# A change to a kernel

A Trainium2 kernel in Tile for eight cores. Each change is traced through the code before it is run; then its result is given, and at the end why.

## The inputs

From the reference program:

~~~python
kernel_name = 'mk_conv_attn_hybrid_d2_conv_nchw384_bd3b13'
~~~

The reference program's inputs, by name, type and shape, before any split over the cores:

~~~text
x: bfloat16 [8, 384, 32, 32]
L0_conv_norm_w: bfloat16 [384]
L0_conv_in_proj_w: bfloat16 [768, 384]
L0_conv_conv1d_w: bfloat16 [384, 4]
L0_conv_conv1d_b: bfloat16 [384]
L0_conv_x_proj_w: bfloat16 [56, 384]
L0_conv_dt_proj_w: bfloat16 [384, 24]
L0_conv_dt_proj_b: bfloat16 [384]
L0_conv_A_log: bfloat16 [384, 16]
L0_conv_D_param: bfloat16 [384]
L0_conv_out_proj_w: bfloat16 [384, 384]
L0_conv_scale_mod: bfloat16 [1]
L0_conv_dw_w: bfloat16 [384, 3, 3]
L0_conv_dw_b: bfloat16 [384]
L0_conv_res_scale: bfloat16 [1]
L1_attn_Wq: bfloat16 [384, 384]
L1_attn_bq: bfloat16 [384]
L1_attn_Wk: bfloat16 [384, 384]
L1_attn_bk: bfloat16 [384]
L1_attn_Wv: bfloat16 [384, 384]
L1_attn_bv: bfloat16 [384]
L1_attn_Wo: bfloat16 [384, 384]
L1_attn_bo: bfloat16 [384]
L1_ffn_c_fc_1: bfloat16 [1536, 32]
L1_ffn_c_fc_2: bfloat16 [1, 12]
L1_ffn_c_proj_1: bfloat16 [32, 1536]
L1_ffn_c_proj_2: bfloat16 [12, 1]
~~~

## The kernel

This version passes the check below. Parts that the changes do not touch are left out, as marked.

~~~python
from contextlib import ExitStack
import concourse.bass as bass
from concourse import mybir
ACT = mybir.ActivationFunctionType
ALU = mybir.AluOpType
AX = mybir.AxisListType
ET = mybir.EngineType
BF = mybir.dt.bfloat16
F32 = mybir.dt.float32
PSUM = bass.MemoryType.PSUM
C, T, N, R, H = 384, 1024, 16, 24, 6
J = 3
CHUNKS = [(0, 512), (512, 256), (768, 256)]
POSTS = [(0, 256), (256, 256), (512, 256), (768, 128), (896, 128)]
PB = (2, 2, 2)
P0 = "L0_conv_"
EXPLN = "natural_log_exp_and_others"
def input_shard_spec():
    return {"x": (("core_a", "core_b", "hbm"), None, None, None)}
def rev(ap):
    return ap[:, ::-1]
def pipe(items, stages, deep, mark=None):
    n, k = len(items), len(stages)
    held = [None] * n
    if deep:
        for step in range(n + k - 1):
            for s in range(k - 1, -1, -1):
                i = step - s
                if 0 <= i < n:
                    held[i] = stages[s](items[i], held[i])
            yield mark
        return
    for i in range(n):
        held[i] = stages[0](items[i], None)
        if k > 2 and i:
            stages[2](items[i - 1], held[i - 1])
        yield mark
        held[i] = stages[1](items[i], held[i])
        yield
    if k > 2:
        stages[2](items[-1], held[-1])
        yield
class Plan:
    def __init__(self):
        self.clk = {k: 0.0 for k in "VAGP"}
        self.rd = {}
        self.acc = {}
        self.slot = {}
        self.fill = None
        self.m = 0.0
    def reset(self):
        self.__init__()
    def alloc(self, tile, ring, bufs):
        name = tile[:].tensor.name
        ring.append(name)
        self.slot[name] = self.acc.get(ring[-1 - bufs], 0.0) if len(ring) > bufs else 0.0
        return tile
    def cost(self, key, nm, out, ins, n):
        if key == "P":
            return n * 0.53
        if key == "A":
            return n * 0.86 + 70
        if key == "G":
            return n * 2.03 + 60
        if nm == "tensor_tensor_scan":
            return n * 2.13 + 40
        slow = any(a.space == PSUM or a.dtype == F32 for a in [out] + ins)
        return n * (1.05 if slow else 0.56) + 60
    def keep_busy(self, start, a):
        t = max(self.rd.get(v.tensor.name, 0.0) for v in a[1:3])
        if start:
            t = max(t, self.slot.get(a[0].tensor.name, 0.0))
        while t - self.clk["P"] > 150:
            self.fill()
            self.clk["P"] += 80
    def note(self, key, nm, a, k):
        aps = [v for v in list(a) + list(k.values()) if hasattr(v, "tensor") and hasattr(v, "free_size")]
        if not aps or nm == "dma_start":
            self.clk[key] += 60
            return
        out = k["out"] if "out" in k else aps[0]
        ins = [v for v in aps if v is not out]
        n = max(v.free_size() for v in aps) if nm == "reduce_max" else out.free_size()
        t = self.clk[key]
        for v in ins:
            t = max(t, self.rd.get(v.tensor.name, 0.0))
        if key == "P" and k.get("start"):
            t = max(t, self.slot.pop(out.tensor.name, 0.0))
        f = t + self.cost(key, nm, out, ins, n)
        self.clk[key] = f
        self.rd[out.tensor.name] = f + (180 if key == "P" else 120)
        for v in aps:
            self.acc[v.tensor.name] = f + 100
        self.m = max(self.m, f + 150)
class Eng:
    def __init__(self, e, key, plan):
        self.e, self.key, self.plan = e, key, plan
    def __getattr__(self, nm):
        f = getattr(self.e, nm)
        def g(*a, **k):
            if self.key == "P" and self.plan.fill is not None:
                self.plan.keep_busy(k.get("start"), a)
            r = f(*a, **k)
            self.plan.note(self.key, nm, a, k)
            return r
        return g
def kernel(tc, ins, outs):
    nc = tc.nc
    plan = Plan()
    V, A, G, PE = (Eng(e, k, plan) for e, k in ((nc.vector, "V"), (nc.scalar, "A"), (nc.gpsimd, "G"), (nc.tensor, "P")))
    SP = nc.sync
    out = outs[0]
    X = {k: v[tuple(slice(None) for _ in v.shape)] for k, v in ins.items()}
    es, es_bw, es_pro, es_main = ExitStack(), ExitStack(), ExitStack(), ExitStack()
    pool = lambda st, name, bufs=1, **k: st.enter_context(tc.tile_pool(name=name, bufs=bufs, **k))
    con = pool(es, "con")
    dram = pool(es, "dram", 1, space=bass.MemoryType.DRAM)
    bw = pool(es_bw, "bw", 1, side="right")
    main = pool(es_main, "main")
    pro = pool(es_pro, "pro")
    es_ps = ExitStack()
    px = pool(es_ps, "px", 2, space=PSUM, reuse_waits="tile")
    pyp = pool(es_ps, "py", 1, space=PSUM, reuse_waits="tile")
    pm1 = pool(es_ps, "pm1", 2, space=PSUM, reuse_waits="tile")
    where = {k: pro for k in ("win", "xpw", "dtw", "sq")}
    where["dg1"] = main
    where.update({k: bw for k in ("wo_m", "pj1", "fc1", "dww", "dwd", "xpad", "uf", "ub", "dl1", "duT1", "c1d", "upad",
                                  "winT", "xpT", "dtT", "rstd", "rstb", "c1w", "alog", "Dd", "f2", "p2", "hsb", "nwC",
                                  "dtr", "crow", "du")})
    def T_(shape, dt, name):
        return where.get(name, con).tile(shape, dt, name=name)
    H2 = [slice(0, 512), slice(512, 1024)]
    x_sb = T_([128, J, T], BF, "x_sb")
    xin = X["x"][0].rearrange("c h w -> c (h w)").rearrange("(j p) t -> p j t", p=128)
    win = T_([128, 6, C], BF, "win")
    wr = X[P0 + "in_proj_w"].rearrange("(m p) c -> p m c", p=128)
    SP.dma_start(out=win[:, :3, :], in_=wr[:, :3, :])
    A.dma_start(out=x_sb[:, :, H2[1]], in_=xin[:, :, H2[1]])
    def col(name, key, w=1, eng=SP):
        t = T_([128, J, w], BF, name)
        src = X[key]
        if len(src.shape) == 1:
            a = src.rearrange("(j p o) -> p j o", p=128, o=1)
        elif len(src.shape) == 2:
            a = src.rearrange("(j p) k -> p j k", p=128)
        else:
            a = src.rearrange("(j p) a b -> p j (a b)", p=128)
        eng.dma_start(out=t[:], in_=a)
        return t
    normw = col("normw", P0 + "norm_w", 1, G)
    c1w = col("c1w", P0 + "conv1d_w", 4, A)
    c1b = col("c1b", P0 + "conv1d_b", 1, G)
    xpw = T_([56, C], BF, "xpw")
    SP.dma_start(out=xpw[:], in_=X[P0 + "x_proj_w"])
    dtw = col("dtw", P0 + "dt_proj_w", R, A)
    dtb = col("dtb", P0 + "dt_proj_b", 1, SP)
    alog = col("alog", P0 + "A_log", N, A)
    SP.dma_start(out=x_sb[:, :, H2[0]], in_=xin[:, :, H2[0]])
    SP.dma_start(out=win[:, 3:, :], in_=wr[:, 3:, :])
    Dp = col("Dp", P0 + "D_param")
    dww = col("dww", P0 + "dw_w", 9)
    dwb = col("dwb", P0 + "dw_b")
    sc2 = T_([128, 2], BF, "sc2")
    SP.dma_start(out=sc2[:, 0:1], in_=X[P0 + "scale_mod"].rearrange("(a b) -> a b", a=1).broadcast_to([128, 1]))
    SP.dma_start(out=sc2[:, 1:2], in_=X[P0 + "res_scale"].rearrange("(a b) -> a b", a=1).broadcast_to([128, 1]))
    f2 = T_([128, 12], BF, "f2")
    p2 = T_([128, 12], BF, "p2")
    late = {}
    def late_loads():
        late["wo_m"] = col("wo_m", P0 + "out_proj_w", C)
        fc1 = late["fc1"] = T_([128, 12, 32], BF, "fc1")
        SP.dma_start(out=fc1[:], in_=X["L1_ffn_c_fc_1"].rearrange("(m p) i -> p m i", p=128))
        pj1 = late["pj1"] = T_([32, 1536], BF, "pj1")
        SP.dma_start(out=pj1[:], in_=X["L1_ffn_c_proj_1"])
        SP.dma_start(out=f2[:], in_=X["L1_ffn_c_fc_2"].broadcast_to([128, 12]))
        SP.dma_start(out=p2[:], in_=X["L1_ffn_c_proj_2"].rearrange("a b -> b a").broadcast_to([128, 12]))
        for k in ("bq", "bk", "bv", "bo"):
            late[k] = col(k, "L1_attn_" + k)
    Wq, Wk, Wv, Wo = (T_([128, J, C], BF, k) for k in ("Wq", "Wk", "Wv", "Wo"))
    def big_loads():
        for t_, k in ((Wq, "Wq"), (Wk, "Wk"), (Wv, "Wv"), (Wo, "Wo")):
            SP.dma_start(out=t_[:], in_=X["L1_attn_" + k].rearrange("(j p) k -> p j k", p=128))
# ... lines 183 to 185 left out
    eps6 = T_([128, 1], F32, "eps6")
    nwC, c1b_f, dtb_f, dwb_f, bo_f, bk_f, bq_f, hb = (T_([128, J, 1], F32, n) for n in (
        "nwC", "c1b_f", "dtb_f", "dwb_f", "bo_f", "bk_f", "bq_f", "hb"))
    negA = T_([128, J, N], F32, "negA")
    c1d = T_([128, J, 4, 128], BF, "c1d")
    Dd = T_([128, J, 1, 128], BF, "Dd")
    dwd = T_([128, J, 9, 128], BF, "dwd")
    rsd = T_([128, J, 128], BF, "rsd")
    upad = T_([128, J, T + 6], BF, "upad")
    xpad = T_([128, J, 34, 34], BF, "xpad")
    sz = T_([128, J, T], BF, "sz")
    uf = T_([128, J, T], BF, "uf")
    ub = T_([128, J, T], BF, "ub")
    dl = [T_([128, J, T], F32, "dl%d" % d) for d in range(2)]
    duT = [T_([128, 8, C], BF, "duT%d" % d) for d in range(2)]
    Bt = [T_([128, 8, N], F32, "Bt%d" % d) for d in range(2)]
    cdram = [dram.tile([N, T], BF, name="cdram%d" % d) for d in range(2)]
    winT = T_([128, J, 2 * C], BF, "winT")
    xpT = T_([128, J, 56], BF, "xpT")
    dtT = T_([R, C], BF, "dtT")
    rstd = T_([128, 512], F32, "rstd")
    rstb = T_([128, T], BF, "rstb")
    ybs = T_([128, J, T], BF, "ybs")
    woT = T_([128, J, C], BF, "woT")
    RT = T_([128, 2, C], BF, "RT")
# ... lines 211 to 217 left out
    hsb = T_([128, N], BF, "hsb")
# ... lines 219 to 224 left out
    xn = lambda j, hf: xpad[:, j, 1 + hf * 16:17 + hf * 16, 1:33]
    def mkdiag(dst, src, w):
        G.affine_select(out=dst, in_=src[:, :, None].broadcast_to([128, w, 128]),
                        pattern=[[0, w], [-1, 128]], base=0, channel_multiplier=1,
                        compare_op=ALU.is_equal, fill=0.0)
    turn1 = [0]
    def pm(dt=F32, w=512, both=False):
        turn1[0] += 1
        if both and turn1[0] % 2:
            t_ = px.tile([128, 1024], F32, name="xp", tag="xp")
            return t_[:, :w] if dt == F32 else t_[:].bitcast(BF)[:, :w]
        return pm1.tile([128, w], dt, name="pm", tag="pm")
    def in_proj(m, hf, b=False):
        ps = pm(both=b)
        for j in range(J):
            PE.matmul(ps[:, :512], winT[:, j, m * 128:(m + 1) * 128], x_sb[:, j, H2[hf]],
                      start=(j == 0), stop=(j == J - 1))
        return ps
    def in_ev(m, hf, ps):
        V.tensor_tensor(upad[:, m, 3 + hf * 512:515 + hf * 512], ps[:, :512], rstd[:], ALU.mult)
    def ms(hf):
        V.tensor_tensor(sq, x_sb[:, :, H2[hf]], x_sb[:, :, H2[hf]], ALU.mult)
        ss = pm()
        for j in range(J):
            PE.matmul(ss[:], ones[:], sq[:, j, :], start=(j == 0), stop=(j == J - 1))
        A.activation(rstd[:], ss[:], ACT.Ln, bias=eps6[:], scale=1.0 / C)
        A.activation(rstd[:], rstd[:], ACT.Exp, scale=-0.5)
    def conv(d, m, hf, b=False):
        ps = pm(both=b)
        for k in range(4):
            o = hf * 512 + (k if d == 0 else 6 - k)
            PE.matmul(ps[:, :512], c1d[:, m, k, :], upad[:, m, o:o + 512], start=(k == 0), stop=(k == 3))
        return ps
    def xproj(u, hf):
        ps = pm()
        for j in range(J):
            PE.matmul(ps[:56, :], xpT[:, j, :], u[:, j, H2[hf]], start=(j == 0), stop=(j == J - 1))
        return ps
    def xp_ev(d, hf, ps, e1, e2):
        e1(dtr[:, H2[hf]], ps[32:56, :])
        e2(crow[:, H2[hf]], ps[:16, :])
        SP.dma_start(out=cdram[d][:, H2[hf]], in_=crow[:, H2[hf]])
    def bproj(u, hf):
        ps = pm()
        for c in range(4):
            for j in range(J):
                o = hf * 512 + c * 128
                PE.matmul(ps[:, c * N:(c + 1) * N], u[:, j, o:o + 128], xpT[:, j, 16:32],
                          start=(j == 0), stop=(j == J - 1))
        return ps
    def b_ev(d, hf, ps, e):
        e(Bt[d][:, hf * 4:hf * 4 + 4, :].rearrange("p c n -> p (c n)"), ps[:, :4 * N])
    def dtproj(j, hf, b=False):
        ps = pm(both=b)
        PE.matmul(ps[:, :512], dtT[:, j * 128:(j + 1) * 128], dtr[:, H2[hf]], start=True, stop=True)
        return ps
    def du_tr(d, u, j, hf, eng, cp):
        du = bw.tile([128, 512], BF, name="du", tag="du", bufs=2)
        eng.tensor_tensor(du[:], dl[d][:, j, H2[hf]], u[:, j, H2[hf]], ALU.mult)
        yield
        tp = pm(BF, 1024)
        for c in range(4):
            PE.transpose(tp[:, c * 128:(c + 1) * 128], du[:, c * 128:(c + 1) * 128], ident[:])
        yield
        cp(duT[d][:, hf * 4:hf * 4 + 4, j * 128:(j + 1) * 128], tp[:, :512].rearrange("p (c e) -> p c e", c=4))
        yield
    LOOKB = 3
    gmb = [False]
    t_py = [None]
# ... lines 294 to 299 left out
    G.affine_select(out=ident[:], in_=ident[:], pattern=[[-1, 128]], base=0, channel_multiplier=1,
                    compare_op=ALU.is_equal, fill=0.0)
# ... lines 302 to 311 left out
    for j in range(J):
# ... lines 313 to 317 left out
        else:
            (A.activation(winT[:, j, :C], tp[:, :C], ACT.Copy, scale=nwC[:, j, :]) if j == 1 else
             V.tensor_scalar(winT[:, j, :C], tp[:, :C], nwC[:, j, :], None, ALU.mult))
    ms(1)
    pss = [in_proj(m, 1, True) for m in range(J)]
# ... lines 323 to 327 left out
    tq = tp[:, :C].rearrange("p (j e) -> p j e", j=J)
    A.copy(xpT[:, :, 0:16], tq[:, :, 40:56])
    A.copy(xpT[:, :, 16:32], tq[:, :, 24:40])
    A.copy(xpT[:, :, 32:56], tq[:, :, 0:24])
    V.tensor_copy(dtb_f[:], dtb[:])
    tp = pm(BF, 1024, True)
    for j in range(J):
        PE.transpose(tp[:R, j * 128:(j + 1) * 128], dtw[:, j, :], ident[:])
    V.tensor_copy(dtT[:], tp[:R, :C])
    for m in range(J):
        ps = conv(1, m, 1, True)
        A.activation(ub[:, m, H2[1]], ps[:, :512], ACT.Silu, bias=c1b_f[:, m, :])
    xp_ev(1, 1, xproj(ub, 1), V.tensor_copy, A.copy)
    bps = bproj(ub, 1)
    for j in range(J):
        ps = dtproj(j, 1, True)
        A.activation(dl[1][:, j, H2[1]], ps[:, :512], ACT.Softplus, bias=dtb_f[:, j, :])
        if j == 0:
            b_ev(1, 1, bps, V.tensor_copy)
            for _ in du_tr(1, ub, 0, 1, V, V.tensor_copy):
                pass
    A.preload_act_table_set(EXPLN)
    A.activation(negA[:], alog[:], ACT.Exp)
    V.tensor_scalar(negA[:], negA[:], -1.0, None, ALU.mult)
    def dg_block(nb, hf):
        for c in range(hf * 4, hf * 4 + 4):
            mkdiag(dg1[:, c, nb * 4:nb * 4 + 4, :], Bt[1][:, c, nb * 4:nb * 4 + 4], 4)
    dg_block(0, 1)
    es_pro_open = [True]
    dAp = hp = cbp = None
    class Tb:
        def __init__(s, j, n, t0, L):
            s.j, s.n, s.t0, s.L = j, n, t0, L
            s.ts = slice(t0, t0 + L)
        def feedA(s):
            s.dA = dAp.tile([128, s.L], F32, name="dA", tag="dA")
            A.activation(s.dA[:], dl[1][:, s.j, s.ts], ACT.Exp, scale=negA[:, s.j, s.n:s.n + 1])
        def feedC(s):
            s.cb = cbp.tile([128, s.L], BF, name="cb", tag="cb")
            SP.dma_start(out=s.cb[:], in_=cdram[1][s.n:s.n + 1, s.ts].broadcast_to([128, s.L]))
        def feedP(s):
            s.xp = px.tile([128, 1024], F32, name="xp", tag="xp")
            for c in range(s.L // 128):
                PE.matmul(s.xp[:, c * 128:(c + 1) * 128], duT[1][:, s.t0 // 128 + c, s.j * 128:(s.j + 1) * 128],
                          dg1[:, s.t0 // 128 + c, s.n, :], start=True, stop=True)
        def scan(s):
            s.h = hp.tile([128, s.L], BF, name="h", tag="h")
            init = hsb[:, s.n:s.n + 1] if s.j == 0 and s.t0 == 0 else 0.0
            V.tensor_tensor_scan(rev(s.h[:]), rev(s.dA[:]), rev(s.xp[:, :s.L]), init, ALU.mult, ALU.add)
        def ymul(s, eng):
            s.pr = hp.tile([128, s.L], BF, name="pr", tag="pr")
            eng.tensor_tensor(s.pr[:], s.h[:], s.cb[:], ALU.mult)
            if s.j == 0 and s.t0:
                A.copy(hsb[:, s.n:s.n + 1], s.h[:, 0:1])
        def yred(s):
            if s.n == 0 and s.t0 + s.L == T:
                t_py[0] = pyp.tile([128, T], F32, name="py", tag="py")
            py = t_py[0]
            for o in range(0, s.L, 512):
                PE.matmul(py[:, s.t0 + o:s.t0 + o + 512], ident[:], s.pr[:, o:o + 512], start=s.n == 0, stop=False)
            if s.n == N - 1 and s.t0 == 0:
                for q in H2:
                    PE.matmul(py[:, q], Dd[:, s.j, 0, :], ub[:, s.j, q], start=False, stop=False)
                    PE.matmul(py[:, q], Dd[:, s.j, 0, :], uf[:, s.j, q], start=False, stop=True)
                A.copy(ybs[:, s.j, :], py[:])
    def bg_lo():
        V.tensor_copy(rstb[:, H2[1]], rstd[:])
        ms(0)
        yield
        V.tensor_copy(rstb[:, H2[0]], rstd[:])
        for m in range(J):
            ps = in_proj(m, 0)
            yield
            in_ev(m, 0, ps)
            if m == 0:
                dg_block(1, 1)
        for m in range(J):
            ps = conv(1, m, 0)
            yield
            A.activation(ub[:, m, H2[0]], ps[:], ACT.Identity, bias=c1b_f[:, m, :])
        dg_block(2, 1)
        yield
        gmb[0] = True
        A.activation(ub[:, :, H2[0]], ub[:, :, H2[0]], ACT.Silu)
        A.preload_act_table_set(EXPLN)
        gmb[0] = False
        yield
        ps = xproj(ub, 0)
        pb = bproj(ub, 0)
        yield
        xp_ev(1, 0, ps, A.copy, A.copy)
        b_ev(1, 0, pb, A.copy)
        yield
        for j in range(J):
            ps = dtproj(j, 0)
            yield
            A.activation(dl[1][:, j, H2[0]], ps[:], ACT.Identity, bias=dtb_f[:, j, :])
        dg_block(3, 1)
        yield
        gmb[0] = True
        A.activation(dl[1][:, :, H2[0]], dl[1][:, :, H2[0]], ACT.Softplus)
        A.preload_act_table_set(EXPLN)
        gmb[0] = False
        yield
        dg_block(0, 0)
        yield from du_tr(1, ub, 0, 0, V, A.copy)
        mark["lo"] = True
        for nb in range(1, 4):
            dg_block(nb, 0)
            yield
            yield
        late_loads()
        for j in (1, 2):
            for hf in (1, 0):
                yield from du_tr(1, ub, j, hf, V, A.copy)
            mark[j] = True
    def bg_rest():
        tz = bw.tile([128, J, 128], BF, name="tz")
        for m in range(J, 2 * J):
            tp = pm(BF, 1024)
            for j in range(J):
                PE.transpose(tp[:, j * 128:(j + 1) * 128], win2[:, m - J, j * 128:(j + 1) * 128], ident[:])
            yield
            for j in range(J):
                A.activation(winT[:, j, m * 128:(m + 1) * 128], tp[:, j * 128:(j + 1) * 128], ACT.Copy,
                             scale=nwC[:, j, :])
        for j in range(J):
            mkdiag(Dd[:, j, :, :], Dp[:, j, :], 1)
        V.tensor_tensor(dww[:], dww[:], nwC[:].broadcast_to([128, J, 9]), ALU.mult)
        for j in range(J):
            for hf in range(2):
                V.tensor_tensor(xn(j, hf), x32(x_sb[:, j, H2[hf]]), x32(rstb[:, H2[hf]]), ALU.mult)
            yield
            mkdiag(dwd[:, j], dww[:, j, :], 9)
        V.tensor_scalar(hb[:], dwb[:], 0.5, None, ALU.mult)
        for m in range(J):
            for hf in range(2):
                ps = pm()
                for j in range(J):
                    PE.matmul(x32(ps[:]), winT[:, j, C + m * 128:C + (m + 1) * 128], xn(j, hf),
                              start=(j == 0), stop=(j == J - 1))
                yield
                A.copy(sz[:, m, H2[hf]], ps[:])
                ps = conv(0, m, hf)
                yield
                A.activation(uf[:, m, H2[hf]], ps[:], ACT.Identity, bias=c1b_f[:, m, :])
        yield
        gmb[0] = True
        A.activation(uf[:], uf[:], ACT.Silu)
        A.preload_act_table_set(EXPLN)
        gmb[0] = False
        mark["uf"] = True
        yield
        yield
        yield
        gmb[0] = True
        A.activation(sz[:], sz[:], ACT.Silu)
        A.preload_act_table_set(EXPLN)
        gmb[0] = False
        yield
        for j in range(J):
            for hf in range(2):
                ps = pm()
                for kk in range(9):
                    dy, dx = kk // 3, kk % 3
                    PE.matmul(x32(ps[:]), dwd[:, j, kk, :],
                              xpad[:, j, hf * 16 + dy:hf * 16 + dy + 16, dx:dx + 32],
                              start=(kk == 0), stop=(kk == 8))
                    if kk == 4:
                        yield
                yield
                A.activation(th[:, j, H2[hf]], ps[:], ACT.Identity, bias=hb[:, j, :], scale=0.5)
        G.tensor_tensor(cs[:], sc2[:, 0:1], sc2[:, 1:2], ALU.mult)
        r2 = bw.tile([128, J, 1], F32, name="r2")
        V.tensor_scalar(r2[:], nwC[:], sc2[:, 1:2], 0.5, ALU.mult, ALU.mult)
        for j in range(J):
            V.tensor_scalar(rsd[:, j, :], ident[:], r2[:, j, :], None, ALU.mult)
        yield
        gmb[0] = True
        A.activation(th, th, ACT.Tanh)
        A.preload_act_table_set(EXPLN)
        gmb[0] = False
        yield
        yield
        for j in range(J):
            for hf in range(2):
                s = H2[hf]
                V.tensor_tensor(x32(th[:, j, s]), x32(th[:, j, s]), xn(j, hf), ALU.mult)
                yield
                ps = pm()
                PE.matmul(ps[:], rsd[:, j, :], th[:, j, s], start=True, stop=False)
                PE.matmul(x32(ps[:]), rsd[:, j, :], xn(j, hf), start=False, stop=False)
                PE.matmul(ps[:], ident[:], x_sb[:, j, s], start=False, stop=True)
                yield
                A.copy(x_sb[:, j, s], ps[:])
        for hf in range(2):
            ps = xproj(uf, hf)
            pb = bproj(uf, hf)
            yield
            xp_ev(0, hf, ps, A.copy, A.copy)
            b_ev(0, hf, pb, A.copy)
        yield
        for j in range(J):
            for hf in range(2):
                ps = dtproj(j, hf)
                yield
                A.activation(dl[0][:, j, H2[hf]], ps[:], ACT.Identity, bias=dtb_f[:, j, :])
        yield
        gmb[0] = True
        A.activation(dl[0][:], dl[0][:], ACT.Softplus)
        A.preload_act_table_set(EXPLN)
        gmb[0] = False
        yield
        for j in range(J):
            for hf in range(2):
                yield from du_tr(0, uf, j, hf, V, A.copy)
        big_loads()
        wo_m, fc1, pj1 = late["wo_m"], late["fc1"], late["pj1"]
        for a, n in ((late["bo"], bo_f), (late["bk"], bk_f)):
            V.tensor_copy(n[:], a[:])
        V.tensor_scalar(bq_f[:], late["bq"][:], 0.125, None, ALU.mult)
        for m_, sg_ in ((mts, 1), (mst, -1)):
# ... lines 550 to 552 left out
        yield
        for k, src in enumerate((f2, p2)):
            A.copy(RT[:, k, :].rearrange("p (a b) -> p a b", b=12), src[:, None, :].broadcast_to([128, 32, 12]))
            G.affine_select(out=RT[:, k, :], in_=RT[:, k, :], pattern=[[1, C]], base=0, channel_multiplier=-12,
# ... lines 557 to 560 left out
        for j in range(J):
            tp = pm(BF, 1024)
            for o in range(J):
                PE.transpose(tp[:, o * 128:(o + 1) * 128], wo_m[:, o, j * 128:(j + 1) * 128], ident[:])
            yield
            A.activation(woT[:, j, :], tp[:, :C], ACT.Copy, scale=cs[:])
# ... lines 567 to 574 left out
        for q in range(2):
            tp = pm(BF, 1024)
            for m in range(6):
                PE.transpose(tp[:32, m * 128:(m + 1) * 128], fc1[:, q * 6 + m, :], ident[:])
            yield
            A.copy(fcT[:32, q * 768:(q + 1) * 768], tp[:32, :768])
        tp = pm(BF, 1024)
        for m in range(12):
            PE.transpose(tp[:, m * 32:(m + 1) * 32], pj1[:, m * 128:(m + 1) * 128], ident[:32, :32])
        yield
        A.copy(pjT[:, :, :32], tp[:, :384].rearrange("p (m i) -> p m i", m=12))
        pb = pm()
        for m in range(J):
            for j in range(J):
                PE.matmul(pb[:, m:m + 1], Wo[:, j, m * 128:(m + 1) * 128], late["bv"][:, j, :],
                          start=(j == 0), stop=(j == J - 1))
        yield
        V.tensor_tensor(bo2[:].rearrange("p j o -> p (j o)"), pb[:, :J],
                        bo_f[:].rearrange("p j o -> p (j o)"), ALU.add)
    mark = {}
    win2 = bw.tile([128, J, C], BF, name="win2")
    G.tensor_copy(win2[:], win[:, 3:, :]) if False else SP.dma_start(out=win2[:], in_=wr[:, 3:, :])
    es_pro.close()
    dAp = pool(es_main, "dAp", LOOKB + 1)
    hp = pool(es_main, "hp", 3)
    cbp = pool(es_main, "cbp", 5)
    def bg_all():
        yield from bg_lo()
        yield from bg_rest()
    bg = bg_all()
    tb = [Tb(0, n, 512, 512) for n in range(N)] + [Tb(0, n, 0, 512) for n in range(N)]
    tb += [Tb(j, n, 0, T) for j in (1, 2) for n in range(N)]
    nb_ = len(tb)
    def need(k):
        t = tb[k]
        while (t.j == 0 and t.t0 == 0 and "lo" not in mark) or (t.j and t.j not in mark):
            if next(bg, "end") == "end":
                break
    nA = nC = 0
    for i in range(-1, nb_ + 2):
        while nA < nb_ and nA <= i + (1 if gmb[0] else LOOKB):
            need(nA)
            tb[nA].feedA()
            nA += 1
        while nC < nb_ and nC <= i + 2:
            tb[nC].feedC()
            nC += 1
        if i + 1 < nb_:
            tb[i + 1].feedP()
        if 0 <= i < nb_:
            tb[i].scan()
        if 1 <= i <= nb_:
            tb[i - 1].ymul(V if (i - 1) % (2 if i <= 16 else 5) == 1 else G)
        if i >= 2:
            if tb[i - 2].n == N - 1 and tb[i - 2].t0 == 0:
                while "uf" not in mark:
                    next(bg)
            tb[i - 2].yred()
        if 0 <= i < nb_:
            for _ in range(PB[0] if i < 16 else PB[1] if i < 32 else PB[2]):
                if next(bg, "end") == "end":
                    mark.setdefault("end", i)
    print("BG end", mark.get("end"), nb_)
    for _ in bg:
        pass
    es_sched.close()
    es_ps.close()
    es_main.close()
    es_bw.close()
    es_sc = ExitStack()
    wk = pool(es, "wk", 1, reuse_waits="tile")
    banks = {}
    for k, n_ in (("a", 1), ("s", 1), ("x", 1), ("r", 1)):
        banks[k] = [(pool(es, "pm_" + k, 1, space=PSUM, reuse_waits="tile"), "pm_" + k, 1)]
    px = pool(es_sc, "px2", 3, space=PSUM, reuse_waits="tile")
    pyp = pool(es_sc, "py2", 1, space=PSUM, reuse_waits="tile")
    rings, turn = {}, {}
    def pm(k="s", dt=F32, w=512):
        turn[k] = turn.get(k, -1) + 1
        p, tag, n_ = banks[k][turn[k] % len(banks[k])]
        return plan.alloc(p.tile([128, w], dt, name=tag, tag=tag), rings.setdefault(tag, []), n_)
    def deep(k):
        return len(banks[k]) > 1
    def W_(shape, dt, name, bufs=1):
        return wk.tile(shape, dt, name=name, tag=name, bufs=bufs)
    hst = W_([128, J, N], BF, "hst")
    vx = W_([128, 8, H, 65], BF, "vx")
    qz = W_([97, H, T], BF, "qz")
    ctx = W_([128, J, T], BF, "ctx")
    gt = ybs
    kz = W_([97, H, T], BF, "kz")
    mb_ = [W_([128, 8], BF, "mb%d" % i) for i in range(2)]
    class Stream:
        def __init__(s, name, gen):
            s.name, s.gen, s.fin, s.blocked, s.last = name, gen, 0.0, False, None
        def pull(s):
            plan.m = 0.0
            r = next(s.gen, "end")
            s.fin = max(s.fin, plan.m)
            s.last = "sync" if r == "sync" else None
            return r
    streams = []
    SLACK = {None: 1500, "sync": 200}
    def unblock(t):
        for o in streams:
            if o.blocked:
                o.blocked, o.fin = False, max(o.fin, t)
    def step():
        c = [s for s in streams if not s.blocked and (not gm[0] or s.name == "P")]
        if not fin[0]:
            v = plan.clk["V"]
            if plan.clk["A"] - 2500 > v or plan.clk["P"] - 1500 > v:
                return False
            c = [s for s in c if s.fin - SLACK[s.last] <= v]
        if not c:
            return False
        s = min(c, key=lambda s: s.fin + (1000 if s.name == "P" else 0))
        r = s.pull()
        if r == "wait":
            s.blocked = True
            return True
        if r == "end":
            streams.remove(s)
        unblock(s.fin)
        return True
    fin, gm, now, pend = [False], [False], [0], []
    def evac(dst, src, scale=None, bias=None):
        n_ = dst.free_size()
        if plan.clk["V"] + n_ * 1.05 + (60 if fin[0] else 3000) < plan.clk["A"] + n_ * 0.86 + 70:
            if bias is None and scale is None:
                V.tensor_copy(dst, src)
            elif bias is None:
                V.tensor_scalar(dst, src, scale, None, ALU.mult)
            elif scale is None:
                V.tensor_scalar(dst, src, bias, None, ALU.add)
            else:
                V.tensor_scalar(dst, src, scale, bias, ALU.mult, ALU.add)
            return
        if bias is None:
            A.activation(dst, src, ACT.Copy, scale=1.0 if scale is None else scale)
        else:
            A.activation(dst, src, ACT.Identity, bias=bias, scale=1.0 if scale is None else scale)
    def evac_r(dst, src, L, m, ts, bias=None):
        ps, plain = src
        if not plain:
            evac(dst, ps[:, :L], None, bias)
        elif bias is None:
            V.tensor_tensor(dst, ps[:, :L], x_sb[:, m, ts], ALU.add)
        else:
            V.scalar_tensor_tensor(dst, ps[:, :L], bias, x_sb[:, m, ts], ALU.add, ALU.add)
    def layernorm(src, L, res, kb, q):
        xc = W_([128, J, L], BF, "xc" + q)
        xh = W_([128, J, L], BF, "xh" + q)
        nm = W_([128, L], BF, "nm" + q)
        rs = W_([128, L], BF, "rs" + q)
        lv = W_([128, L], F32, "lv" + q)
        ps = pm(kb)
        for j in range(J):
            PE.matmul(ps[:, :L], ones[:], src[:, j, :], start=(j == 0), stop=(j == J - 1))
        yield
        A.activation(nm[:], ps[:, :L], ACT.Copy, scale=-1.0 / C)
        yield "sync"
        V.tensor_tensor(xc[:], src, nm[:, None, :].broadcast_to([128, J, L]), ALU.add)
        V.tensor_tensor(xh[:], xc[:], xc[:], ALU.mult)
        yield
# ... lines 740 to 752 left out
        ts = slice(t0, t0 + L)
        def mm(m, _):
            ps = pm("r")
            for j in range(J):
                PE.matmul(ps[:, :L], woT[:, j, m * 128:(m + 1) * 128], gt[:, j, ts], start=(j == 0),
                          stop=fin[0] and j == J - 1)
            if not fin[0]:
                PE.matmul(ps[:, :L], ident[:], x_sb[:, m, ts], start=False, stop=True)
            return ps, fin[0]
# ... lines 762 to 778 left out
        def pevac(it, ps):
            kind, m = it
            if kind == "v":
                evac(vx[:, t0 // 128 + m, :, :64], ps[:, :C].rearrange("p (h e) -> p h e", h=H))
                return
            for hh in range(2):
                p = slice(hh * 64, hh * 64 + 64)
                if kind == "k":
                    evac(kz[:64, 2 * m + hh, ts], ps[p, :L], None, bk_f[p, m, :])
                else:
                    evac(qz[:64, 2 * m + hh, ts], ps[p, :L], 0.125, bq_f[p, m, :])
        yield from pipe([("k", 0), ("q", 0), ("k", 1), ("q", 1), ("k", 2), ("q", 2)]
                        + [("v", c) for c in range(L // 128)], [proj, pevac], deep("r"))
    def maxi(b):
        S = 128 * b + 128
# ... lines 794 to 798 left out
        def sc(it, _):
            h, pc, s0, s1, lastp = it
            ps = pm("x")
            if lastp:
                PE.matmul(ps[:, s1 - s0 - 128:s1 - s0], ident[:], mts[:], start=True, stop=False,
                          skip_group_check=True)
            PE.matmul(ps[:, :s1 - s0], qz[:96, h, q_], kz[:96, h, s0:s1],
                      start=not lastp, stop=True, skip_group_check=True)
            return ps
        def rmax(it, ps):
            h, pc, s0, s1, lastp = it
            V.reduce_max(mx[:, h, pc:pc + 1], ps[:, :s1 - s0], axis=AX.X)
            if lastp and h == H - 1:
                if np_ == 2:
                    V.tensor_tensor(mx[:, :, 0], mx[:, :, 0], mx[:, :, 1], ALU.max)
                V.tensor_scalar(mb[:, :H], mx[:, :, 0], -1.0, None, ALU.mult)
# ... lines 815 to 827 left out
        def st(it, _):
            h, s0, s1 = it
            ps = pm()
            for sb in range(s0, s1):
                d_ = ps[:, (sb - s0) * 128:(sb - s0 + 1) * 128]
                dgl = sb == nsb - 1
                if dgl:
                    PE.matmul(d_, ident[:], mst[:], start=True, stop=False, skip_group_check=True)
                PE.matmul(d_, kz[:, h, sb * 128:(sb + 1) * 128], qz[:, h, q_],
                          start=not dgl, stop=True, skip_group_check=True)
            return ps
        def ex(it, ps):
            h, s0, s1 = it
            w = (s1 - s0) * 128
            pt = W_([128, 512], BF, "pt", 3)
            A.activation(pt[:, :w], ps[:, :w], ACT.Exp)
            return pt
        def pv(it, pt):
            h, s0, s1 = it
            if not hold:
                hold.append(pm("a"))
            for sb in range(s0, s1):
                PE.matmul(hold[0][:, h * 65:h * 65 + 65], pt[:, (sb - s0) * 128:(sb - s0 + 1) * 128], vx[:, sb, h, :],
                          start=(h == 0 and sb == 0), stop=(h == H - 1 and sb == nsb - 1), skip_group_check=True)
# ... lines 852 to 867 left out
    def post(t0, L, kp):
        ts = slice(t0, t0 + L)
        def wo(m, _):
            ps = pm(kp)
            for j in range(J):
                PE.matmul(ps[:, :L], Wo[:, j, m * 128:(m + 1) * 128], ctx[:, j, ts], start=(j == 0),
                          stop=fin[0] and j == J - 1)
            if not fin[0]:
                PE.matmul(ps[:, :L], ident[:], x_sb[:, m, ts], start=False, stop=True)
            return ps, fin[0]
# ... lines 878 to 891 left out
        def up(m):
            ps = pm(kp)
            for a in range(gp):
                PE.matmul(ps[:, a * L:(a + 1) * L], fcT[:, (gp * m + a) * 128:(gp * m + a + 1) * 128], xr[:],
                          start=True, stop=True)
            return ps
        n_ = 12 // gp
        gm[0] = True
        nb = 2 if deep(kp) else 1
# ... lines 901 to 920 left out
        def dn(m, _):
            ps = pm(kp)
            PE.matmul(ps[:, :L], RT[:, 1, m * 128:(m + 1) * 128], pr[:], start=True, stop=fin[0])
            if not fin[0]:
                PE.matmul(ps[:, :L], ident[:], x_sb[:, m, ts], start=False, stop=True)
            return ps, fin[0]
# ... lines 927 to 934 left out
        def stores():
            for q in range(8):
                SP.dma_start(out=out[q].rearrange("c h w -> c (h w)").rearrange("(j p) t -> p j t", p=128)[:, :, ts],
                             in_=every[:, q, :].rearrange("p (j t) -> p j t", j=J))
        if fin[0]:
            stores()
        else:
# ... lines 942 to 945 left out
    def s_R():
        yield from fills()
        for t0, L in CHUNKS:
            for o in range(0, L, 256):
                w = min(256, L - o)
                while st_["gt"] < (t0 + L) // 128 or lock[0] == "P":
                    yield "wait"
                lock[0] = "R"
# ... lines 954 to 956 left out
                yield
        if fin[0]:
            banks["p"].append(banks["r"].pop())
            idle = pm("r")
            plan.fill = lambda: nc.tensor.matmul(idle[:, :128], ident[:], ones[:], start=True, stop=True,
                                                 skip_group_check=True)
    def s_X():
        for b in range(8):
            while st_["r"] <= b:
                yield "wait"
            yield from maxi(b)
            st_["x"] = b + 1
            yield
    def s_S():
        for b in range(8):
            while st_["x"] <= b:
                yield "wait"
            yield from attn(b)
            st_["s"] = b + 1
            yield
    def s_P():
        for t0, L in POSTS:
            while st_["s"] < (t0 + L) // 128 or (not fin[0] and lock[0] == "R"):
                yield "wait"
            kp = "p" if fin[0] else "r"
            if kp == "r":
                lock[0] = "P"
            yield from post(t0, L, kp)
            if kp == "r":
                lock[0] = None
            yield
    dgs_ = {}
    LOOKA = 5
    def mkdg(ci):
        t0, L = CHUNKS[ci]
        dgs_[ci] = [W_([128, N, 128], BF, "dgf", 8) for _ in range(L // 128)]
        w = 4 if ci == 0 else N
        for n0 in range(0, N, w):
            for c in range(L // 128):
                mkdiag(dgs_[ci][c][:, n0:n0 + w, :], Bt[0][:, t0 // 128 + c, n0:n0 + w], w)
    class Grp:
        def __init__(s, ci, j, n0):
            s.ci, s.j, s.n0 = ci, j, n0
            s.t0, s.L = CHUNKS[ci]
            s.G = 512 // s.L
        def feedA(s):
            L, G_ = s.L, s.G
            s.cb = W_([128, G_, L], BF, "cb", 7)
            SP.dma_start(out=s.cb[:], in_=cdram[0][s.n0:s.n0 + G_, s.t0:s.t0 + L][None].broadcast_to([128, G_, L]))
            s.dA = W_([128, G_, L], F32, "dA", LOOKA + 1)
            for i in range(G_):
                A.activation(s.dA[:, i, :], dl[0][:, s.j, s.t0:s.t0 + L], ACT.Exp,
                             scale=negA[:, s.j, s.n0 + i:s.n0 + i + 1])
        def feedP(s):
            L, G_ = s.L, s.G
            s.xp = plan.alloc(px.tile([128, G_, L], F32, name="xp", tag="xp"), rings.setdefault("xp", []), 3)
            for i in range(G_):
                for c in range(L // 128):
                    PE.matmul(s.xp[:, i, c * 128:(c + 1) * 128],
                              duT[0][:, s.t0 // 128 + c, s.j * 128:(s.j + 1) * 128],
                              dgs_[s.ci][c][:, s.n0 + i, :], start=True, stop=True)
        def scan(s):
            s.h = W_([128, s.G, s.L], BF, "h", 4)
            for i in range(s.G):
                init = hst[:, s.j, s.n0 + i:s.n0 + i + 1] if s.ci else 0.0
                V.tensor_tensor_scan(s.h[:, i, :], s.dA[:, i, :], s.xp[:, i, :], init, ALU.mult, ALU.add)
        def ymul(s):
            s.pr = W_([128, s.G, s.L], BF, "pr", 3)
            (V if s.ci == 0 and s.n0 % 6 == 5 else G).tensor_tensor(s.pr[:], s.h[:], s.cb[:], ALU.mult)
            if s.ci + 1 < len(CHUNKS):
                A.copy(hst[:, s.j, s.n0:s.n0 + s.G], s.h[:, :, s.L - 1])
        def yred(s):
            L, ts = s.L, slice(s.t0, s.t0 + s.L)
            if s.n0 == 0:
                t_py[0] = pyp.tile([128, L], F32, name="py", tag="py")
                PE.matmul(t_py[0][:], ident[:], ybs[:, s.j, ts], start=True, stop=False)
            lastg = s.n0 + s.G == N
            for i in range(s.G):
                PE.matmul(t_py[0][:], ident[:], s.pr[:, i, :], start=False, stop=lastg and i == s.G - 1)
            if lastg:
                V.tensor_tensor(gt[:, s.j, ts], t_py[0][:], sz[:, s.j, ts], ALU.mult)
                if s.j == J - 1:
                    st_["gt"] = (s.t0 + L) // 128
                    unblock(plan.clk["V"])
    def fills():
        for h in range(H):
            A.activation(qz[64:96, h, :], x_sb[64:96, 0, :], ACT.Copy, scale=0.0)
            yield
            yield
        for h in range(H):
            A.activation(kz[64:96, h, :], x_sb[64:96, 0, :], ACT.Copy, scale=0.0)
            yield
            yield
            A.activation(kz[96:97, h, :], x_sb[96:97, 0, :], ACT.Copy, scale=0.0, bias=1.0)
            yield
            yield
    streams += [Stream(n_, g_()) for n_, g_ in (("R", s_R), ("X", s_X), ("S", s_S), ("P", s_P))]
    with tc.manual_schedule(engines={ET.PE, ET.DVE, ET.Activation, ET.Pool}):
        A.preload_act_table_set(EXPLN)
        mkdg(0)
        V.memset(vx[:, :, :, 64:65], 1.0)
        groups = [Grp(ci, j, n0) for ci in range(len(CHUNKS)) for j in range(J)
                  for n0 in range(0, N, 512 // CHUNKS[ci][1])]
        plan.reset()
        LOOK, LAG = 2, 2
        nextA = 0
        ng = len(groups)
        seen = {}
        for i in range(-LOOK, ng + LAG):
            while nextA < ng and nextA <= i + (1 if gm[0] else LOOKA):
                groups[nextA].feedA()
                nextA += 1
            if i + LOOK < ng:
                groups[i + LOOK].feedP()
            if 0 <= i < ng:
                g_ = groups[i]
                g_.scan()
                seen[g_.ci] = seen.get(g_.ci, 0) + 1
                if seen[g_.ci] == 8 and g_.ci + 1 < len(CHUNKS):
                    mkdg(g_.ci + 1)
            if 1 <= i <= ng:
                groups[i - 1].ymul()
            if LAG <= i:
                groups[i - LAG].yred()
            if 0 <= i < ng:
                now[0] = i
                while pend and pend[0][0] <= i:
                    pend.pop(0)[1]()
                while step():
                    pass
                if i + 1 == ng or groups[i + 1].ci != groups[i].ci:
                    print("PULLS", groups[i].ci, st_)
        for _, f in pend:
            f()
# ... lines 1091 to 1094 left out
    banks["p"] = [(pool(es_f, "pf_p", 1, space=PSUM, reuse_waits="tile"), "pf_p", 1)]
    fin[0] = True
    unblock(0.0)
    with tc.manual_schedule(engines={ET.PE, ET.DVE, ET.Activation, ET.Pool}):
        while step():
            pass
    assert not streams
    es_f.close()
    es.close()
~~~

## The check

Each version is built for the chip and then run in the instruction-level simulator with its race detector on. The run must end, and the outputs must be finite and agree with the reference within bounds. A version can fail by a data race, a semaphore race, a deadlock, NaN or inf, wrong values, a read of memory that it has not written, or a refusal by the build. The simulator fills memory that was never written with NaN and refuses most reads of bytes that still belong to an earlier tile. Tile gives a tile its slot at its first write; tiles of one tag take their slots in the order in which the code first writes them, while other ready work may be reordered; a deadlock over slots is found when the kernel is built.

## Change 1, to the kernel above

~~~diff
--- before.py
+++ after.py
@@ -12,7 +12,6 @@
 J = 3
 CHUNKS = [(0, 512), (512, 256), (768, 256)]
 POSTS = [(0, 256), (256, 256), (512, 256), (768, 128), (896, 128)]
-PB = (2, 2, 2)
 P0 = "L0_conv_"
 EXPLN = "natural_log_exp_and_others"
 def input_shard_spec():
@@ -47,6 +46,7 @@
         self.acc = {}
         self.slot = {}
         self.fill = None
+        self.col = 0.53
         self.m = 0.0
     def reset(self):
         self.__init__()
@@ -57,7 +57,7 @@
         return tile
     def cost(self, key, nm, out, ins, n):
         if key == "P":
-            return n * 0.53
+            return n * self.col
         if key == "A":
             return n * 0.86 + 70
         if key == "G":
@@ -124,8 +124,8 @@
     pm1 = pool(es_ps, "pm1", 2, space=PSUM, reuse_waits="tile")
     where = {k: pro for k in ("win", "xpw", "dtw", "sq")}
     where["dg1"] = main
-    where.update({k: bw for k in ("wo_m", "pj1", "fc1", "dww", "dwd", "xpad", "uf", "ub", "dl1", "duT1", "c1d", "upad",
-                                  "winT", "xpT", "dtT", "rstd", "rstb", "c1w", "alog", "Dd", "f2", "p2", "hsb", "nwC",
+    where.update({k: bw for k in ("wo_m", "pj1", "fc1", "dww", "dwd", "xpad", "ub", "dl1", "duT1", "c1d", "upad",
+                                  "winT", "xpT", "dtT", "rstd", "rstb", "c1w", "alog", "f2", "p2", "hsb", "nwC",
                                   "dtr", "crow", "du")})
     def T_(shape, dt, name):
         return where.get(name, con).tile(shape, dt, name=name)
@@ -387,27 +387,24 @@
                 PE.matmul(py[:, s.t0 + o:s.t0 + o + 512], ident[:], s.pr[:, o:o + 512], start=s.n == 0, stop=False)
             if s.n == N - 1 and s.t0 == 0:
                 for q in H2:
-                    PE.matmul(py[:, q], Dd[:, s.j, 0, :], ub[:, s.j, q], start=False, stop=False)
-                    PE.matmul(py[:, q], Dd[:, s.j, 0, :], uf[:, s.j, q], start=False, stop=True)
+                    PE.matmul(py[:, q], Dd[:, s.j, 0, :], ub[:, s.j, q], start=False, stop=True)
                 A.copy(ybs[:, s.j, :], py[:])
     def bg_lo():
         V.tensor_copy(rstb[:, H2[1]], rstd[:])
         ms(0)
-        yield
+        yield "sync"
         V.tensor_copy(rstb[:, H2[0]], rstd[:])
         for m in range(J):
             ps = in_proj(m, 0)
-            yield
+            yield "sync"
             in_ev(m, 0, ps)
-            if m == 0:
-                dg_block(1, 1)
         for m in range(J):
             ps = conv(1, m, 0)
             yield
             A.activation(ub[:, m, H2[0]], ps[:], ACT.Identity, bias=c1b_f[:, m, :])
-        dg_block(2, 1)
         yield
         gmb[0] = True
+        plan.clk["A"] += 2500
         A.activation(ub[:, :, H2[0]], ub[:, :, H2[0]], ACT.Silu)
         A.preload_act_table_set(EXPLN)
         gmb[0] = False
@@ -422,20 +419,17 @@
             ps = dtproj(j, 0)
             yield
             A.activation(dl[1][:, j, H2[0]], ps[:], ACT.Identity, bias=dtb_f[:, j, :])
-        dg_block(3, 1)
         yield
         gmb[0] = True
+        plan.clk["A"] += 2500
         A.activation(dl[1][:, :, H2[0]], dl[1][:, :, H2[0]], ACT.Softplus)
         A.preload_act_table_set(EXPLN)
         gmb[0] = False
         yield
-        dg_block(0, 0)
         yield from du_tr(1, ub, 0, 0, V, A.copy)
         mark["lo"] = True
-        for nb in range(1, 4):
-            dg_block(nb, 0)
-            yield
-            yield
+        for j in range(J):
+            mkdiag(Dd[:, j, :, :], Dp[:, j, :], 1)
         late_loads()
         for j in (1, 2):
             for hf in (1, 0):
@@ -451,8 +445,6 @@
             for j in range(J):
                 A.activation(winT[:, j, m * 128:(m + 1) * 128], tp[:, j * 128:(j + 1) * 128], ACT.Copy,
                              scale=nwC[:, j, :])
-        for j in range(J):
-            mkdiag(Dd[:, j, :, :], Dp[:, j, :], 1)
         V.tensor_tensor(dww[:], dww[:], nwC[:].broadcast_to([128, J, 9]), ALU.mult)
         for j in range(J):
             for hf in range(2):
@@ -473,6 +465,7 @@
                 A.activation(uf[:, m, H2[hf]], ps[:], ACT.Identity, bias=c1b_f[:, m, :])
         yield
         gmb[0] = True
+        plan.clk["A"] += 2500
         A.activation(uf[:], uf[:], ACT.Silu)
         A.preload_act_table_set(EXPLN)
         gmb[0] = False
@@ -481,6 +474,7 @@
         yield
         yield
         gmb[0] = True
+        plan.clk["A"] += 2500
         A.activation(sz[:], sz[:], ACT.Silu)
         A.preload_act_table_set(EXPLN)
         gmb[0] = False
@@ -504,6 +498,7 @@
             V.tensor_scalar(rsd[:, j, :], ident[:], r2[:, j, :], None, ALU.mult)
         yield
         gmb[0] = True
+        plan.clk["A"] += 2500
         A.activation(th, th, ACT.Tanh)
         A.preload_act_table_set(EXPLN)
         gmb[0] = False
@@ -512,6 +507,8 @@
         for j in range(J):
             for hf in range(2):
                 s = H2[hf]
+                if j + hf == 0:
+                    yield "sync"
                 V.tensor_tensor(x32(th[:, j, s]), x32(th[:, j, s]), xn(j, hf), ALU.mult)
                 yield
                 ps = pm()
@@ -534,6 +531,7 @@
                 A.activation(dl[0][:, j, H2[hf]], ps[:], ACT.Identity, bias=dtb_f[:, j, :])
         yield
         gmb[0] = True
+        plan.clk["A"] += 2500
         A.activation(dl[0][:], dl[0][:], ACT.Softplus)
         A.preload_act_table_set(EXPLN)
         gmb[0] = False
@@ -588,7 +586,7 @@
             for j in range(J):
                 PE.matmul(pb[:, m:m + 1], Wo[:, j, m * 128:(m + 1) * 128], late["bv"][:, j, :],
                           start=(j == 0), stop=(j == J - 1))
-        yield
+        yield "sync"
         V.tensor_tensor(bo2[:].rearrange("p j o -> p (j o)"), pb[:, :J],
                         bo_f[:].rearrange("p j o -> p (j o)"), ALU.add)
     mark = {}
@@ -601,7 +599,19 @@
     def bg_all():
         yield from bg_lo()
         yield from bg_rest()
+    class Stream:
+        def __init__(s, name, gen):
+            s.name, s.gen, s.fin, s.blocked, s.last = name, gen, 0.0, False, None
+        def pull(s):
+            plan.m = 0.0
+            r = next(s.gen, "end")
+            s.fin = max(s.fin, plan.m)
+            s.last = "sync" if r == "sync" else None
+            return r
     bg = bg_all()
+    bgs = Stream("B", bg)
+    plan.reset()
+    plan.col = 0.7
     tb = [Tb(0, n, 512, 512) for n in range(N)] + [Tb(0, n, 0, 512) for n in range(N)]
     tb += [Tb(j, n, 0, T) for j in (1, 2) for n in range(N)]
     nb_ = len(tb)
@@ -610,6 +620,13 @@
         while (t.j == 0 and t.t0 == 0 and "lo" not in mark) or (t.j and t.j not in mark):
             if next(bg, "end") == "end":
                 break
+    done = {(0, 1)}
+    def diags(k):
+        t = tb[min(k, nb_ - 1)]
+        q = (t.n // 4, 0 if t.t0 == 0 else 1)
+        if q not in done and (q[1] or "lo" in mark) and not t.j:
+            done.add(q)
+            dg_block(*q)
     nA = nC = 0
     for i in range(-1, nb_ + 2):
         while nA < nb_ and nA <= i + (1 if gmb[0] else LOOKB):
@@ -620,21 +637,28 @@
             tb[nC].feedC()
             nC += 1
         if i + 1 < nb_:
+            need(i + 1)
+            diags(i + 1)
             tb[i + 1].feedP()
         if 0 <= i < nb_:
             tb[i].scan()
         if 1 <= i <= nb_:
-            tb[i - 1].ymul(V if (i - 1) % (2 if i <= 16 else 5) == 1 else G)
+            t = tb[i - 1]
+            tg = max(plan.clk["G"], plan.rd.get(t.h[:].tensor.name, 0.0)) + 2.05 * t.L
+            t.ymul(V if tg > plan.clk["V"] + 0.9 * tb[min(i, nb_ - 1)].L else G)
+        diags(i + 4)
         if i >= 2:
-            if tb[i - 2].n == N - 1 and tb[i - 2].t0 == 0:
-                while "uf" not in mark:
-                    next(bg)
             tb[i - 2].yred()
         if 0 <= i < nb_:
-            for _ in range(PB[0] if i < 16 else PB[1] if i < 32 else PB[2]):
-                if next(bg, "end") == "end":
-                    mark.setdefault("end", i)
-    print("BG end", mark.get("end"), nb_)
+            while "end" not in mark:
+                v, room = plan.clk["V"], 0.45 * tb[i].L
+                if max(bgs.fin - (50 if bgs.last else room), plan.clk["P"] - room, plan.clk["A"] - 1500,
+                       plan.clk["G"] - 2500) > v:
+                    break
+                if bgs.pull() == "end":
+                    mark["end"] = i
+    print("PULLS BG end", mark.get("end"), nb_)
+    plan.col = 0.53
     for _ in bg:
         pass
     es_sched.close()
@@ -664,15 +688,6 @@
     gt = ybs
     kz = W_([97, H, T], BF, "kz")
     mb_ = [W_([128, 8], BF, "mb%d" % i) for i in range(2)]
-    class Stream:
-        def __init__(s, name, gen):
-            s.name, s.gen, s.fin, s.blocked, s.last = name, gen, 0.0, False, None
-        def pull(s):
-            plan.m = 0.0
-            r = next(s.gen, "end")
-            s.fin = max(s.fin, plan.m)
-            s.last = "sync" if r == "sync" else None
-            return r
     streams = []
     SLACK = {None: 1500, "sync": 200}
     def unblock(t):
@@ -1001,7 +1016,7 @@
             s.G = 512 // s.L
         def feedA(s):
             L, G_ = s.L, s.G
-            s.cb = W_([128, G_, L], BF, "cb", 7)
+            s.cb = W_([128, G_, L], BF, "cb", 6)
             SP.dma_start(out=s.cb[:], in_=cdram[0][s.n0:s.n0 + G_, s.t0:s.t0 + L][None].broadcast_to([128, G_, L]))
             s.dA = W_([128, G_, L], F32, "dA", LOOKA + 1)
             for i in range(G_):
@@ -1030,6 +1045,7 @@
             if s.n0 == 0:
                 t_py[0] = pyp.tile([128, L], F32, name="py", tag="py")
                 PE.matmul(t_py[0][:], ident[:], ybs[:, s.j, ts], start=True, stop=False)
+                PE.matmul(t_py[0][:], Dd[:, s.j, 0, :], uf[:, s.j, ts], start=False, stop=False)
             lastg = s.n0 + s.G == N
             for i in range(s.G):
                 PE.matmul(t_py[0][:], ident[:], s.pr[:, i, :], start=False, stop=lastg and i == s.G - 1)
~~~

### Trace

1. Hunks in order.
- `PB` is deleted. `Plan` gains `self.col = 0.53`, used in `cost`.
- `uf` and `Dd` leave the `bw` key list, so `T_` places them in `con`.
- `Tb.yred` drops the `Dd` × `uf` matmul into `py`; the `ub` one now carries `stop=True`.
- `bg_lo` loses every `dg_block` call, has some yields become `yield "sync"`, and adds 2500 to `plan.clk["A"]`. The `Dd` diagonals now follow `mark["lo"] = True`.
- `bg_rest` loses its `Dd` loop and gets more sync yields and clock additions.
- `Stream` moves earlier; `bgs`, `plan.reset()`, `plan.col = 0.7`, `done` and `diags` are added.
- The main loop calls `need(i + 1)` and `diags`, picks the `ymul` engine by clocks, drops the `uf` wait and pulls the background adaptively.
- Phase 2: tag `cb` goes from 7 slots to 6, and `Grp.yred` gains a `Dd` × `uf` matmul into `py2`.

2. Names. The printed use of `PB` is the replaced loop. `plan.reset()` runs `__init__`, which sets `col`, then 0.7 is stored. `Stream.pull` needs only `plan`. `t.h[:].tensor.name` is the form `alloc` already uses on a tile; `t.h` exists, since `scan` of i-1 was emitted one trip earlier. At i = nb_ = 64, `tb[min(i, nb_ - 1)]` is `tb[63]`. The consumers of `bg` compare with `"end"` or ignore the value, so a yielded `"sync"` is harmless.

3. Space. `uf` is 3·1024·2 = 6144 bytes per partition and `Dd` 3·128·2 = 768. In phase 1 `con` gains 6912 and `bw` loses 6912 while both are open: the total stands. In phase 2 `bw` is closed, so growth is 6912, less one `cb` slot of 512·2 = 1024: 5888 net. The full sum cannot be formed, because allocations of `con` and `wk` sit in left-out lines. Some of the large ones (`dgf` 32768, `qz` and `kz` 12288 each, `dA` 12288, `dl0` 12288) come to 81920, under the roughly 208 KiB the Trainium skill gives in "SBUF — State Buffer", but the rest is not summed here. A residual risk stays.

4. Are the `dg1` blocks all written before `feedP` reads them? `done` starts with (0,1), and `dg_block(0, 1)` precedes the loop. `tb[0..15]` have t0 = 512. At i = 0, `diags(i + 4)` gives k = 4, q = (1,1), emitted; `tb[4].feedP()` comes at i = 3. Likewise (2,1) at i = 4 and (3,1) at i = 8. For `tb[16]`, q = (0,0) needs "lo". At i = 13 the `feedA` loop reaches nA = 16 and `need(16)` drives the generator until "lo". Then `diags(17)` at i = 13 emits (0,0), and `feedP` of 16 is at i = 15. (1,0), (2,0), (3,0) follow at k = 20, 24, 28. Even were the early call skipped, `diags(i + 1)` stands directly before `feedP`. `tb[32..63]` read all eight blocks, all written by then; `not t.j` stops further emission. The source `Bt[1]` for half 0 is written by `b_ev(1, 0, pb, A.copy)`, before "lo". No hole here.

5. Is `Dd` written before its first read? That read is `tb[31].yred()` at i = 33. Between `mark["lo"] = True` and the `mkdiag(Dd...)` loop there is no yield, so whoever sees "lo" has also seen `Dd` emitted. "lo" is forced by i = 13. `Dp` is loaded in the prologue. The ordering is settled.

6. The `py` group in phase 1. For j = 0, n = 0, each half opens with `start=s.n == 0`, 512 columns, one bank each. At n = 15, t0 = 0, both halves get `Dd` × `ub` with `start=False, stop=True`, then `A.copy(ybs...)`. Both halves of `ub` passed Silu before "lo". Removing the `while "uf" not in mark` wait removes the protection of the `uf` read, which is also gone, and of `Dd`, whose emission before its first read step 5 has settled.

7. Does the missing D·u term return? In `Grp.yred`, at n0 = 0, the ident × `ybs` matmul has `start=True`; then `Dd` × `uf[:, s.j, ts]` with start and stop false; then the `pr` matmuls, the last with stop. Operands are bf16 [128,128] and [128,L], L ≤ 512, in SBUF; output is one PSUM bank. In "PSUM — Partial Sum Buffer" the skill has the opening flag clear the bits and later matmuls add where the bit is set, which matches. The sum is ybs + D·uf + Σpr: the same terms as before, with one bf16 rounding shifted. `uf` gets its Silu in `bg_rest`, and `for _ in bg: pass` drains that generator before phase 2. `uf` and `Dd` live in `con`, which `es_bw.close()` does not release. Values agree.

8. Background pace. Could pulling less leave an input missing? `need` forces `mark[1]` at nA = 32 and `mark[2]` at nA = 48, and the final drain covers the rest. Could the adaptive `while` spin? Each turn either breaks or advances a finite generator. `gmb[0]` is set and cleared with no yield between, so the loop never sees it true. Only the background takes `pm1` tiles in this phase; at most two are held (`ps`, `pb`) against 2 slots. Program order inside the background, and therefore any alias made in left-out lines, is kept.

9. `ymul` on V or G. Operands `h`, `cb`, `pr` are SBUF bf16, legal on both, and both engines were already used. Rings: h holds i and i-1, pr i-1 and i-2, within 3 slots. No issue arises.

10. `cb` with 6 slots: does it block? At trip i, `feedA` runs up to group i+5 before `ymul` of i-1 is emitted, so seven groups' `cb` are named at once. First trips: i = -2 feeds 0..3, i = -1 feeds 4, i = 0 feeds 5, i = 1 feeds 6. Group 6 needs group 0's slot, whose reader `groups[0].ymul()` is emitted later in trip 1. A cycle is possible only if that reader waits on group 6's load.

11. Following it: the load is `SP.dma_start`, and SP is not in `engines={ET.PE, ET.DVE, ET.Activation, ET.Pool}`, so it can be deferred while other ready work goes on. `ymul(0)` needs `scan(0)` and `cb` 0; `scan(0)` needs `dA` 0 and `xp` 0. The Act exps behind the load write `dA` 6, which takes `dA` 0's slot (6 slots), and `scan(0)` was emitted at trip 0. Nothing on Pool or DVE ahead of `ymul(0)` reads `cb` 6. Middle trip i = 20: load 25 waits for `ymul(19)`, same shape. Last: loads end at ng-1 with no successor. The slot is given at first write, so the load merely comes later, its waits generated. No cycle, and no overwrite before the read.

12. Left-out parts of attn, bg_rest, layernorm, maxi, post, pre, proj and s_R are not altered by any hunk and are not judged.

13. Weighing: the riskiest access is the sixth-slot `cb` load traced ahead of the `ymul` that frees its slot. The line `SP.dma_start(out=s.cb[:], ...)`, on a queue outside the manual engines, closes it. Next is the uncounted phase 2 space. Neither shows a failure; the forecast is that the version passes.

Verdict before the run: it passes the check (chance of passing: 84 in 100).

### Result

The version passed the check.

## Why change 1 passed

A near version read memory that it had not written, or went out of bounds:

~~~text
concourse.bass_interp.WorkerFailure: Worker process crashed during simulation: 1 (exit code 1), 2 (exit code 1), 3 (exit code 1), 4 (exit code 1), 5 (exit code 1), 6 (exit code 1), 7 (exit code 1), 8 (exit code 1)
Worker 1 raised RuntimeError: Attempt to read data for sbuf tensor dg1_198 (id: 68) accessed memory that's uninitialized
(The other workers' errors are in this exception's `raised`, and on stderr.)
~~~

From that version to this one:

~~~diff
--- before.py
+++ after.py
@@ -399,11 +399,8 @@
             yield "sync"
             in_ev(m, 0, ps)
-            if m == 0:
-                dg_block(1, 1)
         for m in range(J):
             ps = conv(1, m, 0)
             yield
             A.activation(ub[:, m, H2[0]], ps[:], ACT.Identity, bias=c1b_f[:, m, :])
-        dg_block(2, 1)
         yield
         gmb[0] = True
@@ -423,5 +420,4 @@
             yield
             A.activation(dl[1][:, j, H2[0]], ps[:], ACT.Identity, bias=dtb_f[:, j, :])
-        dg_block(3, 1)
         yield
         gmb[0] = True
@@ -431,11 +427,6 @@
         gmb[0] = False
         yield
-        dg_block(0, 0)
         yield from du_tr(1, ub, 0, 0, V, A.copy)
         mark["lo"] = True
-        for nb in range(1, 4):
-            dg_block(nb, 0)
-            yield
-            yield
         for j in range(J):
             mkdiag(Dd[:, j, :, :], Dp[:, j, :], 1)
@@ -630,4 +621,11 @@
             if next(bg, "end") == "end":
                 break
+    done = {(0, 1)}
+    def diags(k):
+        t = tb[min(k, nb_ - 1)]
+        q = (t.n // 4, 0 if t.t0 == 0 else 1)
+        if q not in done and (q[1] or "lo" in mark) and not t.j:
+            done.add(q)
+            dg_block(*q)
     nA = nC = 0
     for i in range(-1, nb_ + 2):
@@ -640,4 +638,6 @@
             nC += 1
         if i + 1 < nb_:
+            need(i + 1)
+            diags(i + 1)
             tb[i + 1].feedP()
         if 0 <= i < nb_:
@@ -647,4 +647,5 @@
             tg = max(plan.clk["G"], plan.rd.get(t.h[:].tensor.name, 0.0)) + 2.05 * t.L
             t.ymul(V if tg > plan.clk["V"] + 0.9 * tb[min(i, nb_ - 1)].L else G)
+        diags(i + 4)
         if i >= 2:
             tb[i - 2].yred()
~~~

The risk lay in `dg1`. `feedP` multiplies by `dg1[:, s.t0 // 128 + c, s.n, :]`, so the four-state block of that half must be emitted first. The passing kernel emitted these blocks, all but (0, 1), inside `bg_lo`, protected by a fixed pace: `PB = (2, 2, 2)` pulls every trip. The new loop pulls only while the modelled clocks leave room, and may break without pulling.

The near version, its diff shows, kept `dg_block(1, 1)`, `dg_block(2, 1)`, `dg_block(3, 1)` and the half-0 blocks in that generator. `need` forces only `"lo"` and the `j` marks: nothing for `tb[4]` to `tb[13]`, and for `tb[16]` to `tb[29]` only what is emitted up to the first yield after `"lo"`. Its run stopped on an uninitialized read of `dg1_198`. The message does not name the block. In the printed code only `dg_block` writes `dg1` and only `feedP` reads it, so the block was one that the new pace had left unemitted when `feedP` was emitted.

Here `diags(i + 1)` stands directly before `tb[i + 1].feedP()`, and `diags(i + 4)` normally emits earlier. For half 0 the guard `"lo" in mark` is satisfied because `need(i + 1)` precedes it. The deciding rule comes from code and message: a read is ordered only after a write already emitted.

On a chip. No chip run of this version is shown, and a pass in the simulator leaves that open.

The trace in hindsight. The forecast was right. Step 4 decided it: it ran `done`, `diags` and `need` by hand and found each `dg1` block emitted before its `feedP`, with `diags(i + 1)` as the backstop. Its numbers recount: k = 4, 8, 12 fall at i = 0, 4, 8, and `need(16)` comes no later than i = 13. Steps 5 and 6 hold as well. Two side remarks are not exact, and neither changes the forecast. Step 2 says that the consumers of `bg` only compare with `"end"` or ignore the value, but `Stream.pull` also compares it with `"sync"`, which sets `bgs.last` and so only the pace. Step 8 says that program order inside the background is kept, but the `Dd` loop moved from `bg_rest` to `bg_lo` and the `dg_block` calls left the generator.

The result settles step 3's space doubt, which rested partly on left-out allocations, and steps 10 and 11's six-slot `cb` ring, where deferring the `SP` load assumed builder behaviour: 25 - 6 = 19 is right, and the build found no cycle. Step 13 ranked that ring as riskiest, while the near run shows `dg1` was the place that had actually broken.

To carry over. When a fixed number of background pulls per trip becomes a pace set by modelled clocks, list every tile the background writes and check that something forces its emission before each foreground read.
